# A change to a kernel

A Trainium2 kernel in raw Bass for eight cores. Each change is traced through the code before it is run; then its result is given, and at the end why.

## The inputs

From the reference program:

~~~python
kernel_name = 'mk_sandwich_d2_jaxref_1024_3d51f4'
~~~

The reference program's inputs, by name, type and shape, before any split over the cores:

~~~text
L0_attn_x: float32 [8, 2048, 1024]
L0_attn_W_DQ: float32 [1024, 256]
L0_attn_W_UQ: float32 [256, 1024]
L0_attn_W_QR: float32 [256, 512]
L0_attn_W_DKV: float32 [1024, 256]
L0_attn_W_UK: float32 [256, 1024]
L0_attn_W_UV: float32 [256, 1024]
L0_attn_W_KR: float32 [1024, 32]
L0_attn_W_O: float32 [1024, 1024]
L0_ffn_w1: float32 [4096, 1024]
L0_ffn_b1: float32 [4096]
L0_ffn_w2: float32 [1024, 4096]
L0_ffn_b2: float32 [1024]
L1_attn_mask: int32 [2, 2048]
L1_attn_q_w: float32 [1024, 1024]
L1_attn_q_b: float32 [1024]
L1_attn_k_w: float32 [1024, 1024]
L1_attn_k_b: float32 [1024]
L1_attn_v_w: float32 [1024, 1024]
L1_attn_v_b: float32 [1024]
L1_attn_out_w: float32 [1024, 1024]
L1_attn_out_b: float32 [1024]
L1_ffn_w_up: float32 [4096, 1024]
L1_ffn_w_down: float32 [1024, 4096]
~~~

## The kernel

This version passes the check below. Parts that the changes do not touch are left out, as marked.

~~~python
import math
import numpy as np
import ml_dtypes
import concourse.bass as bass
import concourse.mybir as mybir
from concourse.bass_utils import run_bass_kernel_spmd
F32 = mybir.dt.float32
BF16 = mybir.dt.bfloat16
I8 = mybir.dt.int8
AF = mybir.ActivationFunctionType
ALU = mybir.AluOpType
AX = mybir.AxisListType
S = 2048
D = 1024
NT = 16
NCH = 8
H = 16
DHR = 32
DLAT = 256
DFF = 4096
VW = H * 65
EPS_LN = 1e-5
EPS_RMS = 1e-8
EXP_SCALE = float(1.0 / math.sqrt(96.0))
CL_LO = float(np.float32(np.exp(np.float64(-160.0) / math.sqrt(96.0))))
BF = ml_dtypes.bfloat16
WIDTH = {F32: 4, BF16: 2, I8: 1}
def _rope_tables():
# ... lines 29 to 36 left out
    P = np.zeros((32, 32), dtype=BF)
# ... lines 38 to 41 left out
def _qr_perm():
    perm = []
    for h in range(H):
        perm += [h * 32 + 2 * k for k in range(16)]
        perm += [h * 32 + 2 * k + 1 for k in range(16)]
    return np.array(perm)
def _kr_perm():
    return np.array([2 * k for k in range(16)] + [2 * k + 1 for k in range(16)])
def _mask_tri():
    k = np.arange(128)[:, None]
    q = np.arange(128)[None, :]
    return np.ascontiguousarray((q >= k).astype(BF))
def _pieces(lo, hi, grid=512):
    out = []
    while lo < hi:
        n = min(hi - lo, grid - (lo % grid))
        out.append((lo, n))
        lo += n
    return out
class Region:
    def __init__(self, nc, at, end):
        self.nc, self.at, self.end = nc, at, end
    def take(self, name, parts, cols, dt):
        t = self.nc.alloc_sbuf_tensor_at(name, [parts, cols], dt, offset=self.at)
        self.at += -(-cols * WIDTH[dt] // 32) * 32
        assert self.at <= self.end, (name, self.at, self.end)
        return t
class Kern:
    pass
STATS = ("sum", "ssq", "mean", "var", "m2", "sqv", "rstd", "nmr", "r2")
SEMS = ("c_set c_ld x_ld w0_ld v_ssq0 v_sum0 a_sq0 v_st a_st a_lnx v_xq t_tp v_tp t_pre v_pre v_kr "
# ... lines 73 to 78 left out
def allocate(nc, k):
    base = 16512
    top = nc.sbuf_usable_end
    R = Region(nc, base, top)
# ... lines 83 to 86 left out
    k.ones_b = R.take("c_ones_b", 128, 128, BF16)
# ... lines 88 to 104 left out
    R = Region(nc, free, top)
# ... lines 106 to 124 left out
    R = Region(nc, mid, top)
# ... lines 126 to 136 left out
    R = Region(nc, free, top)
    k.w_ob = R.take("w_ob", 128, 8 * D, BF16)
    k.po = {"po0": [R.take(f"po0_{n}", 128, D, F32) for n in ("o0", "o1", "sq0", "sq1")]}
    for b in range(2):
        R = Region(nc, free, top)
# ... lines 142 to 156 left out
        R = Region(nc, mid, top)
# ... lines 158 to 167 left out
        R = Region(nc, mid + 24 * 2048, top)
# ... lines 169 to 171 left out
    R = Region(nc, free, top)
# ... lines 173 to 179 left out
    k.lnT1 = R.take("lnT1", 128, NCH * S, BF16)
# ... lines 181 to 184 left out
    k.sq1 = [R.take(f"sq1{i}", 128, 512, BF16) for i in range(2)]
    k.mx = R.take("mx", 128, 8, F32)
# ... lines 187 to 198 left out
    R = Region(nc, mid, top)
    k.pbuf1 = [R.take(f"pbuf1{i}", 128, 1024, BF16) for i in range(NP1)]
    k.acc1 = R.take("acc1", 128, 1024, F32)
    k.rden = R.take("rden", 128, 512, F32)
    k.attn1 = R.take("attn1", 128, NCH * S, BF16)
    R = Region(nc, after_alw, top)
# ... lines 205 to 208 left out
    k.psA = nc.alloc_psum_tensor("psA", [128, 2048], F32)
    k.psB = nc.alloc_psum_tensor("psB", [128, 2048], F32)
# ... lines 211 to 241 left out
        heads.append([s[0] for s in steps])
    flat = [it for hd in heads for it in hd]
    return heads, flat
def norm_plan(items):
    N = sum(it.kind == "exp" for it in items)
    M = len(items)
# ... lines 248 to 260 left out
def pv_count(head, block, causal):
    per = 24 if causal else 32
    half = block // 2
    if causal:
        return head * per + (8 if half == 0 else 24)
    return head * per + (16 if half == 0 else 32)
LN_BASE = {"ln0": 0, "lnq": 16, "ln1": 32, "lnd": 48}
def pe_transposes(e, k, tag):
    for t in range(NT):
        pe_transpose(e, k, tag, t)
def pe_transpose(e, k, tag, t):
    b = LN_BASE[tag]
    pt = k.tp_ps[t % 2]
    e.wait_ge(k.s["a_lnx"], b + t + 1)
    if t >= 2:
        e.wait_ge(k.s["v_tp"], b + t - 1)
    for c in range(NCH):
        m = e.transpose(pt[:, c * 128:(c + 1) * 128],
                        k.tp_ln[tag][t % 2][:, c * 128:(c + 1) * 128], k.identB[:])
    m.then_inc(k.s["t_tp"], 1)
def act_ln_apply(e, k, tag, scale, bias):
    b = LN_BASE[tag]
    for t in range(NT):
        if t >= 2:
            e.wait_ge(k.s["t_tp"], b + t - 1)
        e.activation(k.tp_ln[tag][t % 2][:], k.xs[:, t * D:(t + 1) * D], AF.Identity,
                     bias=bias[:, t:t + 1], scale=scale[:, t:t + 1]).then_inc(k.s["a_lnx"], 1)
def dve_tp_evac(e, k, tag, fmT, t, per=NT):
    b = LN_BASE[tag]
    e.wait_ge(k.s["t_tp"], b + t + 1)
    e.tensor_copy(fmT[:].rearrange("p (c k) -> p c k", k=per * 128)[:, :, (t % per) * 128:(t % per + 1) * 128],
                  k.tp_ps[t % 2].rearrange("p (c k) -> p c k", k=128)).then_inc(k.s["v_tp"], 1)
ST_BASE = {"ln0": 0, "lnq": 7, "lnd": 15}
def dve_stats(e, k, tag, nth):
# ... lines 295 to 301 left out
    e.wait_ge(k.s["a_st"], nth + 1)
    e.reciprocal(st["rstd"][:], st["sqv"][:]).then_inc(v, 1)
    e.wait_ge(v, b + 5)
    e.tensor_tensor(st["nmr"][:], st["mean"][:], st["rstd"][:], ALU.mult).then_inc(v, 1)
    e.wait_ge(v, b + 6)
    e.tensor_scalar(st["nmr"][:], st["nmr"][:], -1.0, None, ALU.mult).then_inc(v, 1)
def act_stats(e, k, tag):
    st = k.st[tag]
    e.wait_ge(k.s["v_st"], ST_BASE[tag] + 4)
    e.activation(st["sqv"][:], st["var"][:], AF.Sqrt, bias=k.eps[:]).then_inc(k.s["a_st"], 1)
PO_BASE_V = {"po0": 0, "po1": 176}
PO_BASE_A = {"po0": 0, "po1": 48}
PO_V, PO_A = {"po0": 11, "po1": 11}, {"po0": 3, "po1": 3}
PO_NEXT = {"po0": "lnq", "po1": "lnd"}
def po_taken(k, tag, n):
    return k.s["v_ch"], PO_BASE_V[tag] + (n - 1) * PO_V[tag] + 1
def dve_post(e, k, tag, n, i, psum, bias):
    st, po, v, a = k.st["po"], k.po[tag], k.s["v_ch"], k.s["a_ch"]
    b, ab = PO_BASE_V[tag] + n * PO_V[tag], PO_BASE_A[tag] + n * PO_A[tag]
    o, sq0, sq1 = po[n % 2], po[2], po[3]
# ... lines 322 to 329 left out
    e.wait_ge(v, b)
    e.reduce_sum(st["sum"][:, i:i + 1], o[:], axis=AX.X).then_inc(v, 1)
    e.wait_ge(a, ab + 2)
    e.reduce_sum(st["ssq"][:, i:i + 1], sq0[:], axis=AX.X).then_inc(v, 1)
    e.wait_ge(v, b + 1)
    e.tensor_scalar(st["mean"][:, i:i + 1], st["sum"][:, i:i + 1], 1.0 / D, None, ALU.mult).then_inc(v, 1)
# ... lines 336 to 341 left out
    e.wait_ge(a, ab + 3)
    e.reciprocal(st["rstd"][:, i:i + 1], st["sqv"][:, i:i + 1]).then_inc(v, 1)
    e.wait_ge(v, b + 7)
    e.tensor_scalar(sq1[:], o[:], st["mean"][:, i:i + 1], st["rstd"][:, i:i + 1],
                    ALU.subtract, ALU.mult).then_inc(v, 1)
    e.wait_ge(v, b + 8)
    x = k.xs[:, i * D:(i + 1) * D]
    e.tensor_tensor(x, x, sq1[:], ALU.add).then_inc(v, 1)
    e.wait_ge(v, b + 9)
    e.reduce_sum(k.st[PO_NEXT[tag]]["sum"][:, i:i + 1], x, axis=AX.X).then_inc(v, 1)
def act_post(e, k, tag, n, i):
    st, po, v, a = k.st["po"], k.po[tag], k.s["v_ch"], k.s["a_ch"]
# ... lines 354 to 378 left out
def l0_sync(e, k):
    for dst, src in ((k.identB, "identB"), (k.identF, "identF"), (k.mask0, "mask0"),
                     (k.cos32, "cos32"), (k.sig32, "sig32"), (k.swap32, "swap32")):
        e.dma_start(out=dst[:], in_=k.h[src]).then_inc(k.s["c_ld"], 16)
    e.dma_start(out=k.xs[:].rearrange("p (t d) -> p t d", d=D),
                in_=k.h["x"].rearrange("(t p) d -> p t d", p=128)).then_inc(k.s["x_ld"], 16)
# ... lines 385 to 396 left out
    heads, _ = k.l0
# ... lines 398 to 417 left out
def l0_tensor(e, k):
# ... lines 419 to 436 left out
    for nq in range(4):
# ... lines 438 to 444 left out
    for nq in range(4):
        mm = e.matmul(k.psB[:, nq * 512:(nq + 1) * 512][0:32, :], k.swap32[:],
                      k.krr[:, nq * 512:(nq + 1) * 512], start=True, stop=True)
    mm.then_inc(k.s["t_pre"], 1)
    for kc in range(NT):
# ... lines 450 to 461 left out
    heads, flat = k.l0
    def project(it, h):
        f, base = it.kc, it.slot * 1024
        if it.kind == "sw":
            e.wait_ge(k.s["a_it"], flat[it.i - (3 if f == 0 else 3)].done[1])
        wb, wid, src, rows = {"qc": (k.w_uqb, 64, k.c_qb, 64), "qr": (k.w_qrb, 32, k.c_qb, 32),
                              "kc": (k.w_ukb, 64, k.c_kvb, 64), "sw": (None, 0, None, 32)}[it.kind]
        step = 512 if it.kind == "qr" else D
        for g in range(2):
            nq = f * 2 + g
            out = k.psA[:, base + g * 512: base + (g + 1) * 512][0:rows, :]
            if it.kind == "sw":
                mm = e.matmul(out, k.swap32[:], k.qraw[:, nq * 512:(nq + 1) * 512], start=True, stop=True)
            else:
                for lk in range(2):
                    mm = e.matmul(out, wb[:, lk * step + h * wid: lk * step + (h + 1) * wid],
                                  src[:, lk * S + nq * 512: lk * S + (nq + 1) * 512],
                                  start=(lk == 0), stop=(lk == 1))
        mm.then_inc(k.s["t_it"], 1)
    def slot_free(it):
        if it.i >= 2:
            sem, val = flat[it.i - 2].done
            e.wait_ge(k.s[sem], val)
# ... lines 485 to 488 left out
    for h in range(H):
        items = heads[h + 1]
        N = sum(it.kind == "exp" for it in items)
        M = len(items)
        ticks = norm_plan(items)
        qh, kh = k.qh[h % 2], k.kh[h % 2]
        made = {(x.kind, x.kc): x for x in heads[h]}
        def scores(it):
            slot_free(it)
            if it.kc == 0:
                e.wait_ge(k.s["a_it"], max(made["qc", it.half].done[1], made["kc", 0].done[1]))
                e.wait_ge(k.s[f"d_qr{it.half}"], 16 * (h + 1))
            if it.kc == 8:
                e.wait_ge(k.s["a_it"], made["kc", 1].done[1])
            base = it.slot * 1024
            for lo, nn in _pieces(base + it.q0 - it.half * 1024, base + 1024):
# ... lines 505 to 508 left out
        def pv(it):
            e.wait_ge(k.s["v_p"], it.e + 1)
            if it.kc == 0 and h:
                e.wait_ge(k.s["v_nm"], 4 * (h - 1) + 2 * it.half + 2)
            for gq, nn in _pieces(it.q0, it.q1):
                blk = gq // 512
                lo = it.pslot * 1024 + gq - it.half * 1024
                mm = e.matmul(k.psB[:, gq:gq + nn][0:65, :],
                              k.v0[:, it.kc * VW + h * 65: it.kc * VW + h * 65 + 65],
                              k.pbuf[:, lo:lo + nn],
                              start=(it.kc == 0), stop=(it.kc == min(15, blk * 4 + 3)))
            mm.then_inc(k.s["t_pv"], 1)
        def spread(b):
            e.wait_ge(k.s["v_r"], 4 * h + b + 1)
            e.wait_ge(k.s["a_sc"], 4 * h + b + 1)
            e.matmul(k.psB[0:64, b * 512:(b + 1) * 512], k.ones_f[0:1, 0:64], k.rrow[b % 2][:],
                     start=True, stop=True).then_inc(k.s["t_bc"], 1)
        for n in range(M + 2):
            if n < N:
# ... lines 528 to 543 left out
def l0_vector(e, k):
    e.memset(k.eps[:], EPS_LN).then_inc(k.s["c_set"], 1)
    e.memset(k.ones_f[:], 1.0).then_inc(k.s["c_set"], 1)
    e.memset(k.ones_b[:], 1.0).then_inc(k.s["c_set"], 1)
    e.memset(k.ones_cf[:], 1.0).then_inc(k.s["c_set"], 1)
    e.memset(k.nb80[:], float(-80.0 / math.sqrt(96.0))).then_inc(k.s["c_set"], 1)
    e.memset(k.v0[:].rearrange("p (k c) -> p k c", c=65)[:, :, 64:65], 1.0).then_inc(k.s["c_set"], 1)
    st = k.st["ln0"]
    e.wait_ge(k.s["x_ld"], 16)
    e.reduce_sum(st["sum"][:], k.xs[:].rearrange("p (t d) -> p t d", d=D), axis=AX.X).then_inc(k.s["v_sum0"], 1)
    for t in range(NT):
        e.wait_ge(k.s["a_sq0"], t + 1)
        e.reduce_sum(st["ssq"][:, t:t + 1], k.sq[t % 2][:], axis=AX.X).then_inc(k.s["v_ssq0"], 1)
    e.wait_ge(k.s["v_sum0"], 1)
    e.wait_ge(k.s["v_ssq0"], NT)
# ... lines 559 to 571 left out
    for hf in range(2):
# ... lines 573 to 575 left out
        e.tensor_tensor(k.scr1[:, 0:1024], k.krr[:, c0:c1], k.cos32[:, c0:c1], ALU.mult).then_inc(v, 1)
        e.tensor_tensor(k.kr_b[:, c0:c1], k.psB[:, c0:c1][0:32, :], k.sig32[:, c0:c1], ALU.mult).then_inc(v, 1)
        e.wait_ge(v, 3 * hf + 2)
        e.tensor_tensor(k.kr_b[:, c0:c1], k.scr1[:, 0:1024], k.kr_b[:, c0:c1], ALU.add).then_inc(v, 1)
    e.wait_ge(k.s["c_set"], 6)
    for kc in range(NT):
# ... lines 582 to 586 left out
    for h in range(-1, H):
        items = heads[h + 1]
        N = sum(it.kind == "exp" for it in items)
        M = len(items)
# ... lines 591 to 605 left out
        def rope(it):
# ... lines 607 to 618 left out
            e.tensor_tensor(k.qraw[:, c0:c1], k.scr1[:, 0:1024], k.qraw[:, c0:c1], ALU.add).then_inc(k.s["v_sf"], 2)
        def norm(what, b):
            g = 4 * h + b
            if what == "s1":
                e.wait_ge(k.s["t_pv"], pv_count(h, b, True))
                if g >= 2:
                    e.wait_ge(k.s["t_bc"], g - 1)
                e.reciprocal(k.rrow[b % 2][:], k.psB[64:65, b * 512:(b + 1) * 512]).then_inc(k.s["v_r"], 1)
                return
            e.wait_ge(k.s["t_bc"], g + 1)
            if h % 2 == 0:
                out = k.attn[0:64, (h // 2) * S + b * 512:(h // 2) * S + (b + 1) * 512]
            else:
                if h >= 3 and b == 0:
                    e.wait_ge(k.s["d_as"], 16 * (h // 2))
                out = k.astage[:, b * 512:(b + 1) * 512]
            e.tensor_tensor(out, k.scrA[b % 2][:], k.psB[0:64, b * 512:(b + 1) * 512],
                            ALU.mult).then_inc(k.s["v_nm"], 1)
# ... lines 637 to 650 left out
def l0_scalar(e, k):
# ... lines 652 to 662 left out
    for h in range(-1, H):
        items = heads[h + 1]
        M = len(items)
# ... lines 666 to 686 left out
        def stage(b):
            g = 4 * h + b
            e.wait_ge(k.s["t_pv"], pv_count(h, b, True))
            if g >= 2:
                e.wait_ge(k.s["v_nm"], g - 1)
            e.activation(k.scrA[b % 2][:], k.psB[0:64, b * 512:(b + 1) * 512],
                         AF.Identity).then_inc(k.s["a_sc"], 1)
# ... lines 694 to 704 left out
FF = (dict(tag="lnq", src1="w1t", src2="w2t"), dict(tag="lnd", src1="wupt", src2="wdnt"))
NW, NRAW, AHEAD = 6, 4, 4
TILES = (4, 5, 6, 7, 0, 1, 2, 3)
def ff_used(b, p, i):
    if i < 32:
        return "t_up", (b * 2 + p) * 32 + (i // 2) * 2 + 2
    oh, hp = divmod(i - 32, 16)
    return "t_dn", ((b * 2 + p) * 2 + oh) * 23 + (hp + 1 if hp < 15 else 23)
def ff_slot_loads(b, v):
    first = [64 + (s - 64) % NW for s in range(NW)]
    per = [len(range(f, 128, NW)) for f in first]
    s = v % NW
    return 16 * (b * per[s] + (v - first[s]) // NW + 1)
def ff_slot_stores(b, i):
    s = i % NW
    return 16 * (b * len(range(s, 64, NW)) + i // NW + 1)
def ff_source(k, b, i):
    if i < 32:
        hg, kh = divmod(i, 2)
        return k.h[FF[b]["src1"]][kh * 512:(kh + 1) * 512, hg * 256:(hg + 1) * 256].rearrange(
            "(k p) m -> p k m", p=128)
    oh, hp = divmod(i - 32, 16)
    return k.h[FF[b]["src2"]][hp * 256:(hp + 1) * 256, oh * 512:(oh + 1) * 512].rearrange(
        "(k p) m -> p k m", p=128)
# ... lines 729 to 784 left out
def ff_posts(b, p, x):
    return (p * 8 + x) * 2 if b == 0 else 32 + (p * 8 + x) * 3
# ... lines 787 to 802 left out
def ff_bank(k, tt):
    return k.psA[:, tt * 512:(tt + 1) * 512] if tt < 4 else k.psB[:, (tt - 4) * 512:(tt - 3) * 512]
def ff_pair(k, u):
    return (k.psA[:, 0:1024], k.psA[:, 1024:2048], k.psB[:, 1024:2048])[u % 3]
def ff_taken(k, b, p, oh, tt):
    x = TILES.index(tt)
    return k.s["a_o" if x % 2 == 0 else "v_o"], ((b * 2 + p) * 2 + oh) * 4 + x // 2 + 1
def ff_wait_unit(e, k, b, p, i):
    if p == 0:
        e.wait_ge(k.s["q2"], b * 64 + i + 1)
    else:
        v = 64 + i
        e.wait_ge(k.s[f"wl{v % NW}"], ff_slot_loads(b, v))
def ff_tensor(e, k, b):
# ... lines 817 to 822 left out
    else:
        e.wait_ge(*po_taken(k, "po1", NT))
        for wi in range(2):
# ... lines 826 to 828 left out
            e.matmul(k.psA[:, 0:64][0:1, :], k.ones_cf[:], k.alA[:, wi * 64:(wi + 1) * 64],
                     start=True, stop=True).then_inc(k.s["t_af"], 1)
            e.wait_ge(k.s["v_af"], 5 * wi + 4)
            e.matmul(k.psA[:, 0:1], k.ones_f[0:1, :], k.atot[:, 2 + wi:3 + wi],
                     start=True, stop=True).then_inc(k.s["t_af"], 1)
        e.wait_ge(k.s["v_af"], 10)
    for t in range(8):
# ... lines 836 to 866 left out
    def free(tt):
        if oh:
            e.wait_ge(*ff_taken(k, b, p, 0, tt))
        elif tt in (4, 5):
            if p:
                e.wait_ge(*ff_taken(k, b, p - 1, 1, tt))
            else:
                e.wait_ge(k.s["v_tp"], LN_BASE[FF[b]["tag"]] + NT)
        else:
            e.wait_ge(k.s[evac], b * 64 + p * 32 + {3: 30, 0: 31, 1: 32}[tt // 2])
    def tile(hc, tt):
        w = f.wb[(p * 64 + 32 + oh * 16 + hc // 2) % NW]
        if hc == 0:
            free(tt)
            if b == 0:
                e.matmul(ff_bank(k, tt), k.row0[:], k.B2R[:, oh * 512:(oh + 1) * 512], start=True, stop=False)
        return e.matmul(ff_bank(k, tt), f.hbuf[:, hc * 1024 + tt * 128:hc * 1024 + (tt + 1) * 128],
                        w[:, (hc % 2) * 512:(hc % 2 + 1) * 512], start=(hc == 0 and b == 1), stop=(hc == 31))
# ... lines 885 to 910 left out
def ff_quant1(e, k, b, f, i):
    e.wait_ge(k.s[f"wr{i % NRAW}"], 16 * (b * 16 + i // NRAW + 1))
    if i >= 2:
        e.wait_ge(k.s["q2"], b * 64 + i - 1)
    scale = 64.0 if b == 0 else k.ainv[0 if i < 32 else 1][:]
    e.tensor_scalar(f.wqi[i % 2][:], f.raw[i % NRAW][:], scale, None, ALU.mult).then_inc(k.s["v_q1"], 1)
def ff_quant2_free(e, k, b, i):
    e.wait_ge(k.s["v_q1"], b * 64 + i + 1)
    if i >= NW:
        sem, n = ff_used(b, 0, i - NW)
        e.wait_ge(k.s[sem], n)
        e.wait_ge(k.s[f"ws{i % NW}"], ff_slot_stores(b, i - NW))
def ff_quant2_act(e, k, b, f, i):
    ff_quant2_free(e, k, b, i)
    e.activation(f.wb[i % NW][:], f.wqi[i % 2][:], AF.Identity, scale=1.0 / 64.0).then_inc(k.s["q2"], 1)
def ff_quant2_dve(e, k, b, f, i):
    ff_quant2_free(e, k, b, i)
    e.tensor_scalar(f.wb[i % NW][:], f.wqi[i % 2][:], 1.0, -1.0, ALU.min, ALU.max).then_inc(k.s["q2"], 1)
def ff_half(f, p, oh, tt):
    mem = f.xT[p][:] if oh == 0 else f.hbuf[:, 23 * 1024:31 * 1024]
    return mem.bitcast(F32)[:, tt * 512:(tt + 1) * 512]
def ff_copy_out(e, k, b, f, p, oh, mine):
    for x, tt in enumerate(TILES):
        if x % 2 != mine:
            continue
        e.wait_ge(k.s["t_dn"], ((b * 2 + p) * 2 + oh) * 23 + 16 + x)
        if mine == 0:
            e.activation(ff_half(f, p, oh, tt), ff_bank(k, tt), AF.Identity).then_inc(k.s["a_o"], 1)
        else:
            e.tensor_copy(ff_half(f, p, oh, tt), ff_bank(k, tt)).then_inc(k.s["v_o"], 1)
def ff_half_stats(e, k, b, f, p, oh, x):
    tt = TILES[x]
    e.wait_ge(*ff_taken(k, b, p, oh, tt))
    e.bn_stats(k.bn[:, tt * 12 + oh * 6:tt * 12 + oh * 6 + 6], ff_half(f, p, oh, tt)).then_inc(k.s["v_bn"], 1)
    if oh:
        n = (b * 2 + p) * 16 + 9 + x
        e.wait_ge(k.s["v_bn"], n)
        if p or b:
            e.wait_ge(k.s["g_n"], (b * 2 + p) * 8)
        e.bn_aggr(k.mv[:, 2 * tt:2 * tt + 2], k.bn[:, tt * 12:tt * 12 + 12]).then_inc(k.s["v_ag"], 1)
# ... lines 951 to 966 left out
def ff_normalise(e, k, b, f, p, x):
    tt = TILES[x]
    e.wait_ge(k.s["g_n"], (b * 2 + p) * 8 + x + 1)
    for oh in range(2):
        o = ff_half(f, p, oh, tt)
        if oh == 0:
            e.wait_ge(*ff_taken(k, b, p, 0, tt))
        m = e.activation(o, o, AF.Identity, bias=k.nm[:, tt:tt + 1], scale=k.rs[:, tt:tt + 1])
    m.then_inc(k.s["a_n"], 1)
def ff_vector(e, k, b):
# ... lines 977 to 992 left out
    else:
        v = k.s["v_af"]
        for wi in range(2):
# ... lines 996 to 998 left out
            e.wait_ge(v, m + 1)
            e.reduce_sum(k.atot[:, wi:wi + 1], k.arow[:, wi * 64:(wi + 1) * 64], axis=AX.X).then_inc(v, 1)
            e.wait_ge(v, m + 2)
            e.reciprocal(k.atot[:, 2 + wi:3 + wi], k.atot[:, wi:wi + 1]).then_inc(v, 1)
            e.wait_ge(v, m + 3)
            e.tensor_scalar(k.atot[:, 2 + wi:3 + wi], k.atot[:, 2 + wi:3 + wi], float(D * DFF), None,
# ... lines 1005 to 1011 left out
    def quantise(t):
        if t >= 2:
            e.wait_ge(k.s["a_lnx"], LN_BASE[tag] + t - 1)
        e.tensor_scalar(k.xq_i8[t % 2][:], k.xs[:, t * D:(t + 1) * D], st["mean"][:, t:t + 1],
                        st["r2"][:, t:t + 1], ALU.subtract, ALU.mult).then_inc(k.s["v_xq"], 1)
    def weight(i):
        ff_quant1(e, k, b, f, i)
        if b == 1:
            ff_quant2_dve(e, k, b, f, i)
# ... lines 1021 to 1031 left out
    else:
# ... lines 1033 to 1037 left out
        e.wait_ge(v, sb + 9)
        e.reciprocal(k.small["lnd_scl"][:], k.lnd["sv"][:]).then_inc(v, 1)
        e.wait_ge(v, sb + 10)
        e.tensor_tensor(k.small["lnd_scl"][:], st["rstd"][:], k.small["lnd_scl"][:], ALU.mult).then_inc(v, 1)
# ... lines 1042 to 1049 left out
    for p in range(2):
        for hc in range(32):
            hg = hc // 2
            u = p * 32 + hc
            if p == 0 and hc % 2 == 0:
                weight(hc + AHEAD)
                weight(hc + AHEAD + 1)
                if 1 <= hg < 9 and b == 0:
                    quantise(7 + hg)
                if 3 <= hg < 11:
# ... lines 1060 to 1066 left out
            else:
# ... lines 1068 to 1072 left out
                else:
                    e.wait_ge(k.s["v_acc"], u)
                    e.tensor_tensor(k.acc[:], k.acc[:], k.sqd[u % 2][:], ALU.add).then_inc(k.s["v_acc"], 1)
            if p and 1 <= hc < 9:
                ff_add(e, k, b, f, 0, hc - 1)
        for oh in range(2):
            for hp in range(16):
                i = 32 + oh * 16 + hp + AHEAD
                if p == 0 and i < 64:
                    weight(i)
                if oh and hp < 8:
                    ff_half_stats(e, k, b, f, p, 0, hp)
                if b == 1 and oh and hp == 0:
                    e.wait_ge(k.s["t_rm"], p + 1)
                    if p:
# ... lines 1088 to 1094 left out
def ff_scalar(e, k, b):
# ... lines 1096 to 1106 left out
    def token_tile(t):
        if b == 0:
            e.wait_ge(k.s["v_xq"], t + 1)
        if t >= 2:
            e.wait_ge(k.s["t_tp"], LN_BASE[tag] + t - 1)
        if b == 0:
            e.activation(k.tp_ln[tag][t % 2][:], k.xq_i8[t % 2][:], AF.Identity,
                         scale=1.0 / 16.0).then_inc(k.s["a_lnx"], 1)
        else:
            e.activation(k.tp_ln[tag][t % 2][:], k.xs[:, t * D:(t + 1) * D], AF.Identity,
                         bias=k.small["lnd_nms"][:, t:t + 1], scale=k.small["lnd_scl"][:, t:t + 1]).then_inc(k.s["a_lnx"], 1)
    for t in range(8):
        token_tile(t)
        if b == 0 and t >= 4:
            ff_quant2_act(e, k, b, f, t - 4)
    for p in range(2):
        for hc in range(32):
            hg = hc // 2
            u = p * 32 + hc
            if p == 0 and hc % 2 == 0:
                if b == 0:
                    ff_quant2_act(e, k, b, f, hc + AHEAD)
                    ff_quant2_act(e, k, b, f, hc + AHEAD + 1)
                if 1 <= hg < 9:
                    token_tile(7 + hg)
            if p and hc == 0:
                e.wait_ge(k.s["t_dn"], (b * 2 + 1) * 2 * 23)
            if p and hc == 23:
                e.wait_ge(k.s["v_add"], b * 32 + 16)
            h = f.hbuf[:, hc * 1024:(hc + 1) * 1024]
# ... lines 1137 to 1139 left out
            else:
# ... lines 1141 to 1143 left out
                if u >= 2:
                    e.wait_ge(k.s["v_acc"], u - 1)
                e.activation(k.sqd[u % 2][:], h, AF.Square).then_inc(k.s["a_sq"], 1)
            if p and 1 <= hc < 9:
                ff_normalise(e, k, b, f, 0, hc - 1)
        for oh in range(2):
            for hp in range(16):
                i = 32 + oh * 16 + hp + AHEAD
                if b == 0 and p == 0 and i < 64:
                    ff_quant2_act(e, k, b, f, i)
            ff_copy_out(e, k, b, f, p, oh, 0)
    for x in range(8):
        ff_normalise(e, k, b, f, 1, x)
NP1 = 4
LAG1 = 2
def l1_fill():
    at = [[] for _ in range(64)]
    for m in range(64):
        at[m * 2 // 5 * 2].append((m // 8, m % 8))
    for u in range(8):
        at[53 + u].append((8 + u, None))
    return at
def l1_pv_at():
    at = [[] for _ in range(64 + LAG1 + 1)]
    for i in range(64):
        at[i // 2 * 2 + 3].append(i)
    return at
def l1_sync(e, k):
    e.wait_ge(k.s["v_mx"], NT)
    e.wait_ge(k.s["a_n"], NT)
    e.dma_start(out=k.qb_r[:], in_=k.h["qb"].rearrange("(c p) -> c p", p=128)).then_inc(k.s["l1b_ld"], 16)
    e.dma_start(out=k.kb_r[:], in_=k.h["kb"].rearrange("(c p) -> c p", p=128)).then_inc(k.s["l1b_ld"], 16)
    e.dma_start(out=k.vrow[:], in_=k.h["vb"].rearrange("(o d) -> o d", o=1)).then_inc(k.s["l1b_ld"], 16)
    for i in range(128):
        if i >= 2:
            e.wait_ge(k.s["v_ab"], i - 1)
        if i < 64:
            c, q = divmod(i, 8)
            src = k.h["wupt"][c * 128:(c + 1) * 128, q * 512:(q + 1) * 512]
        else:
            c, q = divmod(i - 64, 2)
            src = k.h["wdnt"][c * 128:(c + 1) * 128, q * 512:(q + 1) * 512]
        e.dma_start(out=k.alw[i % 2][:], in_=src).then_inc(k.s[f"al{i % 2}"], 16)
    e.wait_ge(k.s["v_at"], 32)
    e.dma_start(out=k.orow[:], in_=k.h["ob"].rearrange("(o d) -> o d", o=1)).then_inc(k.s["ob_ld"], 16)
def l1_gpsimd(e, k):
# ... lines 1190 to 1192 left out
    var = k.mvx[:].rearrange("p (t two) -> p t two", two=2)[:, :, 1]
    g, vv, rstd, nmr = k.s["g_l1"], k.small["ln1_vv"], k.small["ln1_rstd"], k.small["ln1_nmr"]
    e.tensor_scalar(vv[:], var, EPS_LN, None, ALU.add).then_inc(g, 1)
    e.wait_ge(g, 1)
    e.tensor_tensor(rstd[:], vv[:], k.nhalf[:], ALU.pow).then_inc(g, 1)
    e.wait_ge(g, 2)
    e.tensor_tensor(nmr[:], mean, rstd[:], ALU.mult).then_inc(g, 1)
    e.wait_ge(g, 3)
    e.tensor_scalar(nmr[:], nmr[:], -1.0, None, ALU.mult).then_inc(g, 1)
    e.memset(k.ones64[:], 1.0).then_inc(k.s["g_one"], 1)
    e.memset(k.half[:], 0.5).then_inc(k.s["g_one"], 1)
    e.wait_ge(k.s["g_one"], 2)
    for j in range(9):
        if j < 8:
            if j:
                e.wait_ge(k.s["t_f"], 16 * (j - 1) + 8)
            for w, src in ((k.qwb, "qwt"), (k.kwb, "kwt")):
                e.dma_start(out=w[:].rearrange("p (k m) -> p k m", m=128),
                            in_=k.h[src][:, j * 128:(j + 1) * 128].rearrange("(k p) m -> p k m", p=128)
                            ).then_inc(k.s["w_q"], 16)
            if j == 0:
                e.dma_start(out=k.vwT[:].rearrange("p (k m) -> p k m", m=D),
                            in_=k.h["vwt"].rearrange("(k p) m -> p k m", p=128)).then_inc(k.s["w_v"], 16)
        if j >= 1:
            if j >= 3:
                e.wait_ge(k.s["a_e"], 64 * (j - 2))
            e.wait_ge(k.s["v_m2"], j)
            e.tensor_tensor(k.root[:], k.mm2[:, 2:3], k.half[:], ALU.pow).then_inc(k.s["g_rt"], 1)
            e.wait_ge(k.s["g_rt"], j)
            e.tensor_scalar(k.negb[(j - 1) % 2][:], k.root[:], -1.0, None, ALU.mult).then_inc(k.s["g_nb"], 1)
    e.wait_ge(k.s["t_pv1"], 64 * 8)
    e.wait_ge(k.s["v_at"], 32)
    e.dma_start(out=k.owT[:].rearrange("p (k m) -> p k m", m=D),
                in_=k.h["owt"].rearrange("(k p) m -> p k m", p=128)).then_inc(k.s["w_lo"], 16)
def l1_unit(k, j, u):
    lo = 1024 + (u % 2) * 512
    return k.psB[:, lo:lo + 512]
def l1_tensor(e, k):
    for n, raw in enumerate((k.qb_r, k.kb_r)):
        e.wait_ge(k.s["v_l1"], 1 + n)
        e.wait_ge(k.s["l1b_ld"], 48)
        e.transpose(k.psA[:, 0:8], raw[:], k.identF[0:8, 0:8]).then_inc(k.s["t_l1"], 1)
    e.wait_ge(k.s["v_l1"], 3)
    pe_transposes(e, k, "ln1")
    e.wait_ge(k.s["v_tp"], LN_BASE["ln1"] + NT)
    for n2 in range(2):
        e.wait_ge(k.s["v_l1"], 3 + n2)
        e.matmul(k.psB[:, 0:512], k.ones_f[0:1, :], k.vrow[:, n2 * 512:(n2 + 1) * 512],
                 start=True, stop=True).then_inc(k.s["t_l1"], 1)
    def project(j, u, dc):
        if dc == 0:
            if u == 0:
                e.wait_ge(k.s["w_q"], 32 * (j + 1))
            if 16 * j + u >= 2:
                e.wait_ge(k.s["v_f"], 16 * j + u - 1)
        w, nq = (k.qwb, k.kwb)[u // 4], u % 4
        mm = e.matmul(l1_unit(k, j, u), w[:, dc * 128:(dc + 1) * 128],
                      k.lnT1[:, dc * S + nq * 512: dc * S + (nq + 1) * 512],
                      start=(dc == 0), stop=(dc == 7))
        if dc == 7:
            mm.then_inc(k.s["t_f"], 1)
    def bound(j, u):
        e.wait_ge(k.s["v_f"], 16 * j + u - 1)
        e.wait_ge(k.s["v_sq"], 8 * j + u - 7)
        e.matmul(l1_unit(k, j, u), k.ones_b[:], k.sq1[u % 2][:], start=True, stop=True).then_inc(k.s["t_f"], 1)
    for u in range(8):
        for dc in range(NCH):
            project(0, u, dc)
    e.wait_ge(k.s["w_v"], 16)
    for kc in range(NT):
        if kc >= 2:
            e.wait_ge(k.s["v_lv"], kc - 1)
        lo = (kc % 2) * 1024
        for dc in range(NCH):
            for n2 in range(2):
                mm = e.matmul(k.psA[:, lo + n2 * 512: lo + (n2 + 1) * 512],
                              k.lnT1[:, dc * S + kc * 128: dc * S + (kc + 1) * 128],
                              k.vwT[:, dc * D + n2 * 512: dc * D + (n2 + 1) * 512],
                              start=(dc == 0), stop=(dc == 7))
        mm.then_inc(k.s["t_lv"], 1)
        if 1 <= kc <= 8:
            bound(0, 7 + kc)
    e.wait_ge(k.s["v_lv"], NT)
    e.wait_ge(k.s["v_l1"], 5)
    e.wait_ge(k.s["g_one"], 2)
    fill, pv_at = l1_fill(), l1_pv_at()
    def scores(j, i):
        n, b, kc = 64 * j + i, i // 16, i % 16
        qp, kp = k.qp[j % 2], k.kp[j % 2]
        if i == 0:
            e.wait_ge(k.s["v_f"], 16 * j + 8)
        if n >= 2:
            e.wait_ge(k.s["a_e"], n - 1)
        for hh in range(2):
            r = hh * 64
            mm = e.matmul(k.psA[:, (n % 2) * 1024 + hh * 512: (n % 2) * 1024 + (hh + 1) * 512],
                          kp[r:r + 64, kc * 128:(kc + 1) * 128], qp[r:r + 64, b * 512:(b + 1) * 512],
                          start=True, stop=True)
        mm.then_inc(k.s["t_s"], 1)
    def product(j, i):
        n, b, kc = 64 * j + i, i // 16, i % 16
        e.wait_ge(k.s["a_e"], n + 1)
        if kc == 0 and n:
            e.wait_ge(k.s["v_cp"], 4 * j + b)
        p = k.pbuf1[n % NP1]
        for hh in range(2):
            e.matmul(k.psB[hh * 64:(hh + 1) * 64, 0:512],
                     k.v1[:, kc * D + j * 128 + hh * 64: kc * D + j * 128 + (hh + 1) * 64],
                     p[:, hh * 512:(hh + 1) * 512], start=(kc == 0), stop=(kc == 15))
        for hh in range(2):
            mm = e.matmul(k.psB[hh * 64:(hh + 1) * 64, 512:1024], k.ones64[:],
                          p[:, hh * 512:(hh + 1) * 512], start=(kc == 0), stop=(kc == 15))
        mm.then_inc(k.s["t_pv1"], 1)
    for j in range(8):
        for i in range(64):
            scores(j, i)
            if j < 7:
                for u, dc in fill[i]:
                    if dc is None:
                        bound(j + 1, u)
                    else:
                        project(j + 1, u, dc)
            if j and i <= LAG1:
                for x in pv_at[64 + i]:
                    product(j - 1, x)
            for x in pv_at[i]:
                product(j, x)
    for i in range(LAG1 + 1):
        for x in pv_at[64 + i]:
            product(7, x)
    e.wait_ge(k.s["v_at"], 32)
    e.wait_ge(k.s["w_lo"], 16)
    e.wait_ge(k.s["ob_ld"], 16)
    for n2 in range(2):
        if n2:
            e.wait_ge(k.s["v_l1"], 6)
        e.matmul(k.psB[:, 0:512], k.ones_f[0:1, :], k.orow[:, n2 * 512:(n2 + 1) * 512],
                 start=True, stop=True).then_inc(k.s["t_l1"], 1)
    pe_oproj(e, k, "po1", k.attn1, k.owT)
def l1_vector(e, k):
    v = k.s["v_l1"]
    e.wait_ge(k.s["l1b_ld"], 48)
    e.tensor_scalar(k.qb_r[:], k.qb_r[:], 0.125, None, ALU.mult).then_inc(v, 1)
    e.wait_ge(k.s["t_l1"], 1)
    e.tensor_copy(k.qb8[:], k.psA[:, 0:8]).then_inc(v, 1)
    e.wait_ge(k.s["t_l1"], 2)
    e.tensor_copy(k.kbp[:], k.psA[:, 0:8]).then_inc(v, 1)
    for t in range(NT):
        dve_tp_evac(e, k, "ln1", k.lnT1, t)
    for n2 in range(2):
        e.wait_ge(k.s["t_l1"], 3 + n2)
        e.tensor_copy(k.VBC[:, n2 * 512:(n2 + 1) * 512], k.psB[:, 0:512]).then_inc(v, 1)
    e.wait_ge(v, 5)
    def project(j, u):
        q, nq = u < 4, u % 4
        dst = (k.qp if q else k.kp)[j % 2]
        if u == 0 and j >= 2:
            e.wait_ge(k.s["t_s"], 64 * (j - 1))
        e.wait_ge(k.s["t_f"], 16 * j + u + 1)
        e.tensor_scalar(dst[:, nq * 512:(nq + 1) * 512], l1_unit(k, j, u), 0.125 if q else 1.0,
                        (k.qb8 if q else k.kbp)[:, j:j + 1], ALU.mult, ALU.add).then_inc(k.s["v_f"], 1)
    def square(j, x):
        src = (k.qp if x < 4 else k.kp)[j % 2]
        m = 8 * j + x
        if m >= 2:
            e.wait_ge(k.s["t_f"], 16 * j + 8 + x - 1 if x >= 2 else 16 * (j - 1) + 15 + x)
        e.wait_ge(k.s["v_f"], 16 * j + x + 1)
        a = src[:, (x % 4) * 512:(x % 4 + 1) * 512]
        e.tensor_tensor(k.sq1[x % 2][:], a, a, ALU.mult).then_inc(k.s["v_sq"], 1)
    def largest(j, x):
        e.wait_ge(k.s["t_f"], 16 * j + 8 + x + 1)
        e.reduce_max(k.mx[:, x:x + 1], l1_unit(k, j, x), axis=AX.X).then_inc(k.s["v_f"], 1)
        if x == 7:
            if j:
                e.wait_ge(k.s["g_nb"], j)
            vm = k.s["v_mm"]
            e.wait_ge(k.s["v_f"], 16 * j + 16)
            e.reduce_max(k.mm2[:, 0:1], k.mx[:, 0:4], axis=AX.X).then_inc(vm, 1)
            e.reduce_max(k.mm2[:, 1:2], k.mx[:, 4:8], axis=AX.X).then_inc(vm, 1)
            e.wait_ge(vm, 2 * j + 2)
            e.tensor_tensor(k.mm2[:, 2:3], k.mm2[:, 0:1], k.mm2[:, 1:2], ALU.mult).then_inc(k.s["v_m2"], 1)
    for u in range(8):
        project(0, u)
    for kc in range(NT):
        if kc < 8:
            square(0, kc)
        e.wait_ge(k.s["t_lv"], kc + 1)
        e.tensor_tensor(k.v1[:, kc * D:(kc + 1) * D], k.psA[:, (kc % 2) * 1024:(kc % 2 + 1) * 1024],
                        k.VBC[:], ALU.add).then_inc(k.s["v_lv"], 1)
        if 1 <= kc <= 8:
            largest(0, kc - 1)
    def norm(g):
        j, b = g // 4, g % 4
        e.wait_ge(k.s["t_pv1"], 16 * (g + 1))
        if g:
            e.wait_ge(k.s["v_at"], g)
        e.tensor_copy(k.acc1[:], k.psB[:, 0:1024]).then_inc(k.s["v_cp"], 1)
        e.wait_ge(k.s["v_cp"], g + 1)
        e.reciprocal(k.rden[:], k.acc1[:, 512:1024]).then_inc(k.s["v_rc"], 1)
        e.wait_ge(k.s["v_rc"], g + 1)
        e.tensor_tensor(k.attn1[:, j * S + b * 512: j * S + (b + 1) * 512], k.acc1[:, 0:512], k.rden[:],
                        ALU.mult).then_inc(k.s["v_at"], 1)
    def piece(i):
        e.wait_ge(k.s[f"al{i % 2}"], 16 * (i // 2 + 1))
        e.reduce_sum(k.alA[:, i:i + 1], k.alw[i % 2][:], axis=AX.X,
                     apply_absolute_value=True).then_inc(k.s["v_ab"], 1)
    fill, pv_at = l1_fill(), l1_pv_at()
    for j in range(8):
        for i in range(64):
            if j < 7:
                for u, dc in fill[i]:
                    if dc == 7:
                        project(j + 1, u)
                    elif dc is None:
                        largest(j + 1, u - 8)
                if 51 <= i < 59:
                    square(j + 1, i - 51)
            if j and i <= LAG1:
                for x in pv_at[64 + i]:
                    if x % 16 == 15:
                        norm(4 * (j - 1) + x // 16)
            for x in pv_at[i]:
                if x % 16 == 15:
                    norm(4 * j + x // 16)
            if i % 4 == 3:
                piece(16 * j + i // 4)
    norm(31)
    e.wait_ge(k.s["t_l1"], 5)
    e.tensor_copy(k.OBC[:, 0:512], k.psB[:, 0:512]).then_inc(v, 1)
    e.wait_ge(k.s["t_l1"], 6)
    e.tensor_copy(k.OBC[:, 512:1024], k.psB[:, 0:512]).then_inc(v, 1)
    e.wait_ge(v, 7)
    for i in range(NT):
        e.wait_ge(k.s["t_o"], NT + i + 1)
        dve_post(e, k, "po1", i, i, k.psA[:, (i % 2) * 1024:(i % 2 + 1) * 1024], k.OBC)
def l1_scalar(e, k):
    e.wait_ge(k.s["g_l1"], 4)
    act_ln_apply(e, k, "ln1", k.small["ln1_rstd"], k.small["ln1_nmr"])
    e.wait_ge(k.s["v_lv"], NT)
    for n in range(64 * 8):
        j = n // 64
        if n % 64 == 0:
            e.wait_ge(k.s["g_nb"], j + 1)
        e.wait_ge(k.s["t_s"], n + 1)
        if n >= NP1:
            e.wait_ge(k.s["t_pv1"], n - NP1 + 1)
        e.activation(k.pbuf1[n % NP1][:], k.psA[:, (n % 2) * 1024:(n % 2 + 1) * 1024], AF.Exp,
                     scale=1.0, bias=k.negb[j % 2][:]).then_inc(k.s["a_e"], 1)
    for i in range(NT):
        act_post(e, k, "po1", i, i)
def sync_program(e, k):
    l0_sync(e, k)
    ff_sync(e, k, 0)
    l1_sync(e, k)
    ff_sync(e, k, 1)
    for n in range(NT):
        t = n // 8 * 8 + TILES[n % 8]
        e.wait_ge(k.s["v_add"], 32 + 2 * n + 2)
        e.dma_start(out=k.out[t * 128:(t + 1) * 128, :], in_=k.xs[:, t * D:(t + 1) * D]).then_inc(k.s["st_x"], 16)
    e.wait_ge(k.s["st_x"], 16 * NT)
def gpsimd_program(e, k):
    l0_gpsimd(e, k)
    ff_gpsimd(e, k, 0)
    l1_gpsimd(e, k)
    ff_gpsimd(e, k, 1)
    e.wait_ge(k.s["st_x"], 16 * NT)
def tensor_program(e, k):
    l0_tensor(e, k)
    ff_tensor(e, k, 0)
    l1_tensor(e, k)
    ff_tensor(e, k, 1)
def vector_program(e, k):
    l0_vector(e, k)
    e.wait_ge(k.s["a_ch"], PO_BASE_A["po0"] + NT * PO_A["po0"])
    ff_vector(e, k, 0)
    e.wait_ge(k.s["a_n"], NT)
    l1_vector(e, k)
    e.wait_ge(k.s["a_ch"], PO_BASE_A["po1"] + NT * PO_A["po1"])
    ff_vector(e, k, 1)
def scalar_program(e, k):
    l0_scalar(e, k)
    ff_scalar(e, k, 0)
    l1_scalar(e, k)
    ff_scalar(e, k, 1)
def build():
# ... lines 1478 to 1481 left out
    for n, shp in (("x", [S, D]), ("w_dq", [D, DLAT]), ("w_uq", [DLAT, D]),
# ... lines 1483 to 1490 left out
        k.h[n] = nc.dram_tensor(n, shp, F32, kind="ExternalInput").ap()
    for n, shp in (("identB", [128, 128]), ("cos32", [32, S]), ("sig32", [32, S]),
                   ("swap32", [32, 32]), ("mask0", [128, 128])):
        k.h[n] = nc.dram_tensor(n, shp, BF16, kind="ExternalInput").ap()
    k.out = nc.dram_tensor("xout", [S, D], F32, kind="ExternalOutput").ap()
    k.ffn = [None, None]
    allocate(nc, k)
    for b in range(2):
        k.ffn[b].wq = nc.dram_tensor(f"wq{b}_scr", [64, 128, 1024], BF16, kind="Internal").ap()
    psB = k.psB
    k.s = {n: nc.alloc_semaphore(n) for n in SEMS}
    k.l0 = l0_plan()
    k.tp_ps = [psB[:, i * 512:(i + 1) * 512].bitcast(BF16) for i in range(2)]
    with nc.Block() as block:
        block.sync(lambda e: sync_program(e, k))
# ... lines 1506 to 1510 left out
_BUILD_CACHE = {}
def _get(builder, name):
    if name not in _BUILD_CACHE:
        _BUILD_CACHE[name] = builder()
    return _BUILD_CACHE[name]
def kernel(**inputs):
    f32 = lambda a: np.ascontiguousarray(np.asarray(a, dtype=np.float32))
    x = f32(inputs["L0_attn_x"])
    _ = inputs.get("L1_attn_mask")
# ... lines 1520 to 1545 left out
    res = run_bass_kernel_spmd(nc, in_maps, core_ids=list(range(8)))
    out = np.stack([r["xout"] for r in res.results], axis=0)
    return np.ascontiguousarray(out.astype(np.float32))
~~~

## The check

Each version is built for the chip and then run in the instruction-level simulator with its race detector on. The run must end, and the outputs must be finite and agree with the reference within bounds. A version can fail by a data race, a semaphore race, a deadlock, NaN or inf, wrong values, a read of memory that it has not written, or a refusal by the build. The simulator fills memory that was never written with NaN and refuses most reads of bytes that still belong to an earlier tile.

## Change 1, to the kernel above

~~~diff
--- before.py
+++ after.py
@@ -1156,17 +1156,35 @@
         ff_normalise(e, k, b, f, 1, x)
 NP1 = 4
 LAG1 = 2
+ORDER = (0, 1, 2, 3, 4, 8, 9, 5, 10, 11, 6, 12, 7, 13, 14, 15)
+PLACE = {u: x for x, u in enumerate(ORDER)}
+LATE = {13: 54, 14: 55, 15: 57}
 def l1_fill():
+    parts = []
+    for u in ORDER:
+        parts += [(u, c) for c in range(8)] if u < 8 else [(u, None)]
     at = [[] for _ in range(64)]
-    for m in range(64):
-        at[m * 2 // 5 * 2].append((m // 8, m % 8))
-    for u in range(8):
-        at[53 + u].append((8 + u, None))
+    for i in range(64):
+        n = {2: 3, 3: 0, 6: 2, 9: 2}.get(i % 16, 1)
+        for _ in range(n):
+            if parts and (parts[0][0] < 13 or i >= LATE[parts[0][0]]):
+                at[i].append(parts.pop(0))
+    assert not parts
+    return at
+def l1_squares():
+    at, made = [[] for _ in range(64)], {}
+    for i, x in enumerate(l1_fill()):
+        for u, c in x:
+            made[u] = i
+    for x in range(8):
+        i = max(made[8 + x] - 5, made[x] + 1, made[6 + x] + 1 if x >= 2 else 0)
+        assert i < made[8 + x]
+        at[i].append(x)
     return at
 def l1_pv_at():
     at = [[] for _ in range(64 + LAG1 + 1)]
     for i in range(64):
-        at[i // 2 * 2 + 3].append(i)
+        at[i + LAG1 + (1 if i % 16 == 0 else 0)].append(i)
     return at
 def l1_sync(e, k):
     e.wait_ge(k.s["v_mx"], NT)
@@ -1205,7 +1223,7 @@
     for j in range(9):
         if j < 8:
             if j:
-                e.wait_ge(k.s["t_f"], 16 * (j - 1) + 8)
+                e.wait_ge(k.s["t_f"], 16 * (j - 1) + PLACE[7] + 1)
             for w, src in ((k.qwb, "qwt"), (k.kwb, "kwt")):
                 e.dma_start(out=w[:].rearrange("p (k m) -> p k m", m=128),
                             in_=k.h[src][:, j * 128:(j + 1) * 128].rearrange("(k p) m -> p k m", p=128)
@@ -1225,7 +1243,7 @@
     e.dma_start(out=k.owT[:].rearrange("p (k m) -> p k m", m=D),
                 in_=k.h["owt"].rearrange("(k p) m -> p k m", p=128)).then_inc(k.s["w_lo"], 16)
 def l1_unit(k, j, u):
-    lo = 1024 + (u % 2) * 512
+    lo = 1024 + (PLACE[u] % 2) * 512
     return k.psB[:, lo:lo + 512]
 def l1_tensor(e, k):
     for n, raw in enumerate((k.qb_r, k.kb_r)):
@@ -1239,23 +1257,31 @@
         e.wait_ge(k.s["v_l1"], 3 + n2)
         e.matmul(k.psB[:, 0:512], k.ones_f[0:1, :], k.vrow[:, n2 * 512:(n2 + 1) * 512],
                  start=True, stop=True).then_inc(k.s["t_l1"], 1)
+    def bank_free(j, u):
+        n = 16 * j + PLACE[u]
+        if n >= 2:
+            e.wait_ge(k.s["v_f"], n - 1)
     def project(j, u, dc):
         if dc == 0:
             if u == 0:
                 e.wait_ge(k.s["w_q"], 32 * (j + 1))
-            if 16 * j + u >= 2:
-                e.wait_ge(k.s["v_f"], 16 * j + u - 1)
+            bank_free(j, u)
         w, nq = (k.qwb, k.kwb)[u // 4], u % 4
-        mm = e.matmul(l1_unit(k, j, u), w[:, dc * 128:(dc + 1) * 128],
-                      k.lnT1[:, dc * S + nq * 512: dc * S + (nq + 1) * 512],
-                      start=(dc == 0), stop=(dc == 7))
+        for hh in range(2):
+            mm = e.matmul(l1_unit(k, j, u)[hh * 64:(hh + 1) * 64, :],
+                          w[:, dc * 128 + hh * 64: dc * 128 + (hh + 1) * 64],
+                          k.lnT1[:, dc * S + nq * 512: dc * S + (nq + 1) * 512],
+                          start=(dc == 0), stop=(dc == 7))
         if dc == 7:
             mm.then_inc(k.s["t_f"], 1)
     def bound(j, u):
-        e.wait_ge(k.s["v_f"], 16 * j + u - 1)
+        bank_free(j, u)
         e.wait_ge(k.s["v_sq"], 8 * j + u - 7)
-        e.matmul(l1_unit(k, j, u), k.ones_b[:], k.sq1[u % 2][:], start=True, stop=True).then_inc(k.s["t_f"], 1)
-    for u in range(8):
+        for hh in range(2):
+            mm = e.matmul(l1_unit(k, j, u)[hh * 64:(hh + 1) * 64, :], k.ones_b[:, 0:64], k.sq1[u % 2][:],
+                          start=True, stop=True)
+        mm.then_inc(k.s["t_f"], 1)
+    for u in ORDER[:5]:
         for dc in range(NCH):
             project(0, u, dc)
     e.wait_ge(k.s["w_v"], 16)
@@ -1270,8 +1296,13 @@
                               k.vwT[:, dc * D + n2 * 512: dc * D + (n2 + 1) * 512],
                               start=(dc == 0), stop=(dc == 7))
         mm.then_inc(k.s["t_lv"], 1)
-        if 1 <= kc <= 8:
-            bound(0, 7 + kc)
+        if 1 <= kc <= 11:
+            u = ORDER[4 + kc]
+            if u >= 8:
+                bound(0, u)
+            else:
+                for dc in range(NCH):
+                    project(0, u, dc)
     e.wait_ge(k.s["v_lv"], NT)
     e.wait_ge(k.s["v_l1"], 5)
     e.wait_ge(k.s["g_one"], 2)
@@ -1348,20 +1379,21 @@
         dst = (k.qp if q else k.kp)[j % 2]
         if u == 0 and j >= 2:
             e.wait_ge(k.s["t_s"], 64 * (j - 1))
-        e.wait_ge(k.s["t_f"], 16 * j + u + 1)
+        e.wait_ge(k.s["t_f"], 16 * j + PLACE[u] + 1)
         e.tensor_scalar(dst[:, nq * 512:(nq + 1) * 512], l1_unit(k, j, u), 0.125 if q else 1.0,
                         (k.qb8 if q else k.kbp)[:, j:j + 1], ALU.mult, ALU.add).then_inc(k.s["v_f"], 1)
     def square(j, x):
         src = (k.qp if x < 4 else k.kp)[j % 2]
-        m = 8 * j + x
-        if m >= 2:
-            e.wait_ge(k.s["t_f"], 16 * j + 8 + x - 1 if x >= 2 else 16 * (j - 1) + 15 + x)
-        e.wait_ge(k.s["v_f"], 16 * j + x + 1)
+        if x >= 2:
+            e.wait_ge(k.s["t_f"], 16 * j + PLACE[6 + x] + 1)
+        elif j:
+            e.wait_ge(k.s["t_f"], 16 * (j - 1) + PLACE[14 + x] + 1)
+        e.wait_ge(k.s["v_f"], 16 * j + PLACE[x] + 1)
         a = src[:, (x % 4) * 512:(x % 4 + 1) * 512]
         e.tensor_tensor(k.sq1[x % 2][:], a, a, ALU.mult).then_inc(k.s["v_sq"], 1)
     def largest(j, x):
-        e.wait_ge(k.s["t_f"], 16 * j + 8 + x + 1)
-        e.reduce_max(k.mx[:, x:x + 1], l1_unit(k, j, x), axis=AX.X).then_inc(k.s["v_f"], 1)
+        e.wait_ge(k.s["t_f"], 16 * j + PLACE[8 + x] + 1)
+        e.reduce_max(k.mx[:, x:x + 1], l1_unit(k, j, 8 + x), axis=AX.X).then_inc(k.s["v_f"], 1)
         if x == 7:
             if j:
                 e.wait_ge(k.s["g_nb"], j)
@@ -1371,52 +1403,63 @@
             e.reduce_max(k.mm2[:, 1:2], k.mx[:, 4:8], axis=AX.X).then_inc(vm, 1)
             e.wait_ge(vm, 2 * j + 2)
             e.tensor_tensor(k.mm2[:, 2:3], k.mm2[:, 0:1], k.mm2[:, 1:2], ALU.mult).then_inc(k.s["v_m2"], 1)
-    for u in range(8):
+    for u in ORDER[:5]:
         project(0, u)
     for kc in range(NT):
-        if kc < 8:
-            square(0, kc)
+        if kc + 1 <= 11 and ORDER[5 + kc] >= 8:
+            square(0, ORDER[5 + kc] - 8)
         e.wait_ge(k.s["t_lv"], kc + 1)
         e.tensor_tensor(k.v1[:, kc * D:(kc + 1) * D], k.psA[:, (kc % 2) * 1024:(kc % 2 + 1) * 1024],
                         k.VBC[:], ALU.add).then_inc(k.s["v_lv"], 1)
-        if 1 <= kc <= 8:
-            largest(0, kc - 1)
-    def norm(g):
+        if 1 <= kc <= 11:
+            u = ORDER[4 + kc]
+            if u >= 8:
+                largest(0, u - 8)
+            else:
+                project(0, u)
+    def norm(g, part):
         j, b = g // 4, g % 4
-        e.wait_ge(k.s["t_pv1"], 16 * (g + 1))
-        if g:
-            e.wait_ge(k.s["v_at"], g)
-        e.tensor_copy(k.acc1[:], k.psB[:, 0:1024]).then_inc(k.s["v_cp"], 1)
-        e.wait_ge(k.s["v_cp"], g + 1)
-        e.reciprocal(k.rden[:], k.acc1[:, 512:1024]).then_inc(k.s["v_rc"], 1)
-        e.wait_ge(k.s["v_rc"], g + 1)
-        e.tensor_tensor(k.attn1[:, j * S + b * 512: j * S + (b + 1) * 512], k.acc1[:, 0:512], k.rden[:],
-                        ALU.mult).then_inc(k.s["v_at"], 1)
+        if part == 0:
+            e.wait_ge(k.s["t_pv1"], 16 * (g + 1))
+            if g:
+                e.wait_ge(k.s["v_at"], g)
+            e.tensor_copy(k.acc1[:], k.psB[:, 0:1024]).then_inc(k.s["v_cp"], 1)
+        elif part <= 4:
+            e.wait_ge(k.s["v_cp"], g + 1)
+            c = (part - 1) * 128
+            e.reciprocal(k.rden[:, c:c + 128], k.acc1[:, 512 + c:640 + c]).then_inc(k.s["v_rc"], 1)
+        else:
+            e.wait_ge(k.s["v_rc"], 4 * g + 4)
+            e.tensor_tensor(k.attn1[:, j * S + b * 512: j * S + (b + 1) * 512], k.acc1[:, 0:512], k.rden[:],
+                            ALU.mult).then_inc(k.s["v_at"], 1)
     def piece(i):
         e.wait_ge(k.s[f"al{i % 2}"], 16 * (i // 2 + 1))
         e.reduce_sum(k.alA[:, i:i + 1], k.alw[i % 2][:], axis=AX.X,
                      apply_absolute_value=True).then_inc(k.s["v_ab"], 1)
-    fill, pv_at = l1_fill(), l1_pv_at()
+    fill, pv_at, sq_at = l1_fill(), l1_pv_at(), l1_squares()
+    todo = []
     for j in range(8):
         for i in range(64):
+            ended = [4 * (j - 1) + x // 16 for x in pv_at[64 + i] if x % 16 == 15] if j and i <= LAG1 else []
+            ended += [4 * j + x // 16 for x in pv_at[i] if x % 16 == 15]
+            for g in ended:
+                norm(g, 0)
+                todo += [(g, part) for part in range(1, 6)]
             if j < 7:
                 for u, dc in fill[i]:
                     if dc == 7:
                         project(j + 1, u)
                     elif dc is None:
                         largest(j + 1, u - 8)
-                if 51 <= i < 59:
-                    square(j + 1, i - 51)
-            if j and i <= LAG1:
-                for x in pv_at[64 + i]:
-                    if x % 16 == 15:
-                        norm(4 * (j - 1) + x // 16)
-            for x in pv_at[i]:
-                if x % 16 == 15:
-                    norm(4 * j + x // 16)
+                for x in sq_at[i]:
+                    square(j + 1, x)
+            if todo and not ended:
+                norm(*todo.pop(0))
             if i % 4 == 3:
                 piece(16 * j + i // 4)
-    norm(31)
+    norm(31, 0)
+    for part in range(1, 6):
+        norm(31, part)
     e.wait_ge(k.s["t_l1"], 5)
     e.tensor_copy(k.OBC[:, 0:512], k.psB[:, 0:512]).then_inc(v, 1)
     e.wait_ge(k.s["t_l1"], 6)
~~~

### Trace

1. Hunks in order.
 - `ORDER`, `PLACE`, `LATE`, new `l1_fill`, `l1_squares`, `l1_pv_at`: slots for projection pieces, bounds, squares and products.
 - `l1_gpsimd`: the `t_f` value that lets `qwb`/`kwb` be reloaded.
 - `l1_unit`: psB bank 2 or 3 by `PLACE[u] % 2`.
 - `l1_tensor`: `bank_free`; `project` and `bound` split into two 64-row matmuls; prologue order for j=0.
 - `l1_vector`: `t_f`/`v_f` values in `project`, `square`, `largest`; prologue order; `norm` in six parts with four `v_rc` increments; new loop order with `todo`.

2. Tables. PLACE is 0:0, 1:1, 2:2, 3:3, 4:4, 8:5, 9:6, 5:7, 10:8, 11:9, 6:10, 12:11, 7:12, 13:13, 14:14, 15:15. Each 16 slots offer 12+3+0+2+2 = 19 places, 76 in all, against 64+8 = 72 parts. Last slots by running sum: u0 6, u1 12, u2 18, u3 25, u4 33, u8 and u9 34, u5 and u10 41, u11 42, u6 and u12 50, u7 and u13 57, u14 58, u15 59. LATE (54, 55, 57) never delays a part, so `assert not parts` holds.

3. `l1_squares` gives x=0: max(29,7)=29; 1: 29; 2: max(36,19,35)=36; 3: 37; 4: 45; 5: 52; 6: 53; 7: max(54,58,58)=58. Each is below its bound's slot (34,34,41,42,50,57,58,59), so the assert holds. Squares run in x order, so the `v_sq` count `8 * j + u - 7` names square u-8.

4. Do `t_f` and `v_f` still count the right units? PE increments `t_f` once per unit, in ORDER, in both prologue (`ORDER[:5]`, then `ORDER[4 + kc]` for kc 1 to 11) and fill. VectorE increments `v_f` in the same order. Unit u of head pair j is therefore number 16j+PLACE[u]+1 on both, which is what `project`, `square` and `largest` wait for.

5. Bank reuse: `n = 16 * j + PLACE[u]`, bank n%2, wait `v_f >= n-1`, so unit n-2, the bank's previous user, has been read. For u5, n=7: bank 3, last held by u8 (place 5), wait 6. For j=1, u0: n=16, wait 15, u14 read. VectorE reads only after `t_f`. No PE write overlaps a VectorE read of the bank.

6. Split matmuls. Outputs at partitions 0-63 and 64-127 occupy different quadrants, and the Trainium skill's PSUM page says that a first matmul clears written bits only over the bank and quadrants it writes, so interleaved `start` on dc=0 does not erase the other half. `then_inc` sits on the second half's matmul; the TensorE page states that matmuls complete in program order. `k.ones_b[:, 0:64]` still sums all 128 partitions, and its memset is old. The weight slice `dc * 128 + hh * 64` delivers output rows hh*64 onward, the same numbers as before.

7. `sq1` reuse: square x≥2 overwrites what bound u=6+x read; wait `PLACE[6 + x] + 1` is that bound. For x<2 and j>0 the wait is 16(j-1)+15+x, u14 or u15 of the previous pair. `sq1[u % 2]` matches `sq1[x % 2]`.

8. Suspicion: `scores` keeps `v_f >= 16j+8`, but now u6 and u7 are places 10 and 12. Are kp columns 1024-2047 read early? For a following pair, PE itself ran `bound(j,15)` first, whose wait is `v_f >= 16j+14`, beyond u7's 13. For j=0 the same bound stands at kc=11, ahead of all scores. All eight projections are covered.

9. Weight reload: u7 is the last reader of `kwb`; `16 * (j - 1) + PLACE[7] + 1` = 13 for j=1. `qwb`'s last reader u3 is earlier. The waits for `w_q` are unchanged and u0 is first.

10. Prologue deadlock? PE kc=1 runs bound 8, needing `v_f` 4 and `v_sq` 1; VectorE does five projections then square 0 before `t_lv`. PE kc=3 projects u5, needing `v_f` 6: largest(0,0), VectorE kc=1. PE kc=4, u10: `v_sq` 3 from VectorE kc=3's start, which needs only `t_f` 6. PE kc=9, u13: square 5 at VectorE kc=8 needs `t_f` 10 (PE kc=5) and `v_f` 8. Square 7 at kc=10 needs `t_f` 14 (PE kc=9) and `v_f` 13 (VectorE kc=8); PE kc=11 consumes it. PE's `v_lv` kc-1 needs only VectorE's add kc-2. Every wait points backwards.

11. Main loop deadlock? pv slots: 0 and 1 at 3, 2 at 4, 15 at 17, 16 and 17 at 19, 62 and 63 at 64 and 65; lists hold 67, and products stay in order. `norm(g,0)` now precedes the fill in VectorE slots 17, 33, 49 and next 1. PE reaches product 15 after its slot 17 fill (a mid-u2 piece); slot 33 is u4's last piece, 49 a mid-u6 piece, 1 a mid-u0 piece. None starts a unit, so none waits for VectorE there. In slot 34, u8, u9, u5 dc0 run: u5 needs largest(u8), which VectorE does in slot 34 with no norm in front. Slot 50's u7 needs u6's read in the same slot, likewise free. Slot 58 square 7 needs u13 from 57. These close.

12. ACT: exp n needs product n-4, issued at slot n-2, or n-1 where (n-4)%16 is 0; scores n needs only exp n-2. Product 16 in slot 19 needs `v_cp` 1 from VectorE slot 17. At the pair boundary, exp 64j needs `g_nb` j+1, which follows largest(j,7) in slot 59 of the previous pair; products 62 and 63 in slots 0 and 1 depend on earlier exps only. No cycle.

13. `norm` parts: part 0 at 17, parts 1 to 5 popped at 18 to 22, long before 33, so `v_at` g is already issued. Reciprocal c covers 0 to 511 in four pieces; the multiply waits `4 * g + 4`, exactly all of them. `acc1` is rewritten only after `v_at`. Norm 27 falls at j=7, slot 1; norm 31 is done once, after the loop, since slot 65 lies beyond j=7. Other users of `v_rc` in left-out lines cannot be seen; every printed one agrees.

14. `qp`/`kp` overwrite: VectorE waits `t_s` 64(j-1) at u0, still the first unit. `mx` and `mm2` keep their waits, u15 being last.

15. Weighing: no fault was met. The riskiest access is the scores read of u6/u7 columns under the unchanged `16 * j + 8`, closed by `bank_free` in `bound(j, 15)`. The forecast is that the version passes.

Verdict before the run: it passes the check (chance of passing: 88 in 100).

### Result

The version passed the check.

## Why change 1 passed

A near version deadlocked:

~~~text
DeadlockException: Deadlock detected!
simulate(): machine quiescent with 5 timeline(s) still parked — deadlock:
  Core 0: DVE waits for an instruction of its own.
  Core 0: DVE is stuck at I-20200 (EventSemaphore, just before kernel.py:1389): v_f (Sem177) is 28 and must be >= 29. DVE I-20205 (TensorScalarPtr, kernel.py:1379) would add 1, but comes 5 instructions after this wait, on the same engine; 99 more instructions would add to it.
[cut]
~~~

From that version to this one:

~~~diff
--- before.py
+++ after.py
@@ -1159,4 +1159,5 @@
 ORDER = (0, 1, 2, 3, 4, 8, 9, 5, 10, 11, 6, 12, 7, 13, 14, 15)
 PLACE = {u: x for x, u in enumerate(ORDER)}
+LATE = {13: 54, 14: 55, 15: 57}
 def l1_fill():
     parts = []
@@ -1165,16 +1166,19 @@
     at = [[] for _ in range(64)]
     for i in range(64):
-        n = {2: 3, 3: 0, 9: 2}.get(i % 16, 1)
+        n = {2: 3, 3: 0, 6: 2, 9: 2}.get(i % 16, 1)
         for _ in range(n):
-            if parts and (parts[0][0] < 13 or i >= 57 + parts[0][0] - 13):
+            if parts and (parts[0][0] < 13 or i >= LATE[parts[0][0]]):
                 at[i].append(parts.pop(0))
     assert not parts
     return at
 def l1_squares():
-    at = [[] for _ in range(64)]
+    at, made = [[] for _ in range(64)], {}
     for i, x in enumerate(l1_fill()):
         for u, c in x:
-            if c is None:
-                at[i - 5].append(u - 8)
+            made[u] = i
+    for x in range(8):
+        i = max(made[8 + x] - 5, made[x] + 1, made[6 + x] + 1 if x >= 2 else 0)
+        assert i < made[8 + x]
+        at[i].append(x)
     return at
 def l1_pv_at():
~~~

The place most easily broken is `square(j + 1, 7)`. VectorE runs its queue in order, and the square waits for `v_f` at `16*j + PLACE[7] + 1`, which VectorE's own `project` of u7 raises. The square must therefore come after that projection in the queue. That rule comes from the code and the message.

In this version the term `made[x] + 1` in `l1_squares` ensures it. Unit u7 ends in slot 57, so `max(54, 58, 58)` puts square 7 in slot 58, still ahead of u15's bound in slot 59. `assert i < made[8 + x]` checks that upper side.

The near version placed the square by `at[i - 5]` alone, and its fill gave 18 places per 16 slots. By the tables u7 ended in slot 60 and u15 in slot 63, so square 7 fell in slot 58, two slots before the projection it needed.

For the pair j=1 the wait is 16 + 12 + 1 = 29. The message has the same number: `v_f` is 28, must be 29, and the increment "comes 5 instructions after this wait, on the same engine". The added `6: 2` makes 19 places per 16 slots and moves u7 to slot 57. That alone would not have helped, since `at[i - 5]` would then put square 7 in slot 54; the new placement would have fitted the old fill too, in slot 62, between u7 in slot 60 and u15 in slot 63. The placement is what removes the fault.

On a chip. No chip run of this version is shown, and a pass in the simulator leaves that open.

The trace in hindsight. The forecast was right. Steps 2 and 3 decided it: the slot sums and `max(54,58,58)` recount correctly. Step 11 then names only u13 for square 7, though u7, also ending in slot 57, is the dependency that hung the near version.

Step 10 is false in "which needs only `t_f` 6": square 2 also waits for `v_f` 3, which VectorE has already raised. Step 12 is false in "scores n needs only exp n-2": at `i == 0` it also waits for `v_f` 16j + 8. Neither alters the finding.

Step 13 left `v_rc` users in left-out lines open; the pass settles that for this check, along with the unchanged `16 * j + 8` wait.

To carry over. When work on in-order engines is reordered by a computed table, list the slot of each increment and of each wait on the same engine, and check that every wait stands after the increment it needs and before the consumer that needs it.
